# A change to a kernel

A Trainium2 kernel in raw Bass. Each change is traced through the code before it is run; then its result is given, and at the end why.

## The inputs

From the reference program:

~~~python
kernel_name = 'mk_macaron_d1_jaxref_r8_c68d62'
_drawn_inputs = setup_inputs
def setup_inputs(seed: int=0):
    np.random.seed(seed)
    _w = jnp.asarray
    def _L0_attn_setup():
        import jax, jax.numpy as jnp
        import numpy as np
        SHIFTS = (-32, -16, -4, -1, 1, 4, 16, 32)
        LN_EPS = 1e-05
        key = jax.random.key(seed)
        k_x, k_g, k_v, k_gm, k_bt = jax.random.split(key, 5)
        B, L, D = (4, 512, 128)
        n = len(SHIFTS) + 1
        scale = 1.0 / np.sqrt(D)
        x = jax.random.normal(k_x, (B, L, D), dtype=jnp.float32)
        gate_W = jax.random.normal(k_g, (n * D, D), dtype=jnp.float32) * scale
        value_W = jax.random.normal(k_v, (D, D), dtype=jnp.float32) * scale
        gamma = jnp.ones((D,), dtype=jnp.float32)
        beta = jnp.zeros((D,), dtype=jnp.float32)
        return {'x': x, 'gate_W': gate_W, 'value_W': value_W, 'gamma': gamma, 'beta': beta}
    _L0_attn_in = _L0_attn_setup()
    def _L0_ffn_setup():
        import jax, jax.numpy as jnp
        import numpy as np
        HIDDEN = 128
        NUM_EXPERTS = 8
        TOP_K = 2
        key = jax.random.key(seed)
        k_x, k_r, k_w1, k_w2 = jax.random.split(key, 4)
        x = jax.random.normal(k_x, (4, 256, HIDDEN), dtype=jnp.float32)
        router_w = jax.random.normal(k_r, (NUM_EXPERTS, HIDDEN), dtype=jnp.float32) * HIDDEN ** (-0.5)
        w1 = jax.random.normal(k_w1, (NUM_EXPERTS, HIDDEN, 2 * HIDDEN), dtype=jnp.float32) * HIDDEN ** (-0.5)
        w2 = jax.random.normal(k_w2, (NUM_EXPERTS, 2 * HIDDEN, HIDDEN), dtype=jnp.float32) * (2 * HIDDEN) ** (-0.5)
        return {'x': x, 'router_w': router_w, 'w1': w1, 'w2': w2}
    _L0_ffn_in = _L0_ffn_setup()
    _d = {'L0_attn_x': _L0_attn_in['x'], 'L0_attn_gate_W': _L0_attn_in['gate_W'], 'L0_attn_value_W': _L0_attn_in['value_W'], 'L0_attn_gamma': _L0_attn_in['gamma'], 'L0_attn_beta': _L0_attn_in['beta'], 'L0_ffn_router_w': _L0_ffn_in['router_w'], 'L0_ffn_w1': _L0_ffn_in['w1'], 'L0_ffn_w2': _L0_ffn_in['w2']}
    _x0 = _d['L0_attn_x']
    _d['L0_attn_x'] = jax.random.normal(jax.random.fold_in(jax.random.key(seed), 1), (4, 1024, 128), dtype=_x0.dtype)
    del _x0
    return _d
def setup_inputs(seed=0):
    import zlib
    import numpy as np
    out = dict(_drawn_inputs(seed))
    spreads = {'L0_attn_gamma': (1.0, 0.2), 'L0_attn_beta': (0.0, 0.1)}
    factors = {}
    for name, (base, spread) in spreads.items():
        noise = np.random.default_rng([zlib.crc32(name.encode()), seed]).standard_normal(out[name].shape)
        drawn = base * np.exp(spread * noise) if base else spread * noise
        out[name] = jnp.asarray(drawn.astype(out[name].dtype))
    for name, factor in factors.items():
        out[name] = (out[name] * factor).astype(out[name].dtype)
    return out
~~~

## The kernel

This version passes the check below. Parts that the changes do not touch are left out, as marked.

~~~python
from contextlib import ExitStack
import concourse.bass as bass
from concourse import mybir
F32 = mybir.dt.float32
F32R = mybir.dt.float32r
ALU = mybir.AluOpType
ACT = mybir.ActivationFunctionType
AX_X = mybir.AxisListType.X
P = 128
SHIFTS = (0, -32, -16, -4, -1, 1, 4, 16, 32)
LN_EPS = 1e-05
BELOW_ALL = -3.0e38
def macaron_program(nc, x_in, gate_W, value_W, gamma, beta, router_w, w1, w2, out):
    BATCH, SEQ, D = x_in.shape
    E, _, FF = w1.shape
    T = BATCH * SEQ
    BLK = 512
    TPB = BLK // P
    NB = T // BLK
    BPS = SEQ // BLK
    FH = FF // P
    NS = len(SHIFTS)
    U = NS + 1
    HALO = max(SHIFTS)
    LAG = 3
    HB = 4
    TPS = SEQ // P
    assert D == P and FH == 2 and BPS == 2 and E % HB == 0 and LAG < HB and E == 8
    MIXW_ROUNDS = (range(0, 4), range(4, 8), range(8, U))
    MIXW_STEPS = (0, 1, 4)
    POOL_UNITS = (2, 5, 8)
    DVE_UNITS = tuple(u for u in range(1, U) if u not in POOL_UNITS)
    NPU, NDU = len(POOL_UNITS), len(DVE_UNITS)
    x_tiles = x_in.rearrange("b s d -> (b s) d").rearrange("(n p) d -> p n d", p=P)
    out_tiles = out.rearrange("b s d -> (b s) d").rearrange("(n p) d -> p n d", p=P)
    def zero(n):
        return isinstance(n, int) and n == 0
    with ExitStack() as ctx:
        def sb(name, shape, dt=F32):
            return ctx.enter_context(nc.sbuf_tensor(name, shape, dt))
        def psum(name, shape):
            return ctx.enter_context(nc.psum_tensor(name, shape, F32))
        def sem(name):
            return ctx.enter_context(nc.semaphore(name))
# ... lines 45 to 56 left out
        scaled_h = sb("scaled_h", [P, HB, FH, BLK])
        h_hi = sb("h_hi", [P, HB, FH, BLK], F32R)
        h_lo = sb("h_lo", [P, HB, FH, BLK], F32R)
        pool_mix = sb("pool_mix", [P, 2, SEQ])
        v_pad = sb("v_pad", [P, 2, SEQ + 2 * HALO])
        mixed = sb("mixed", [P, SEQ])
        acc_d = sb("acc_d", [P, SEQ])
        z_mix = sb("z_mix", [P, TPS, D])
        xn_ffn = sb("xn_ffn", [P, TPB, D])
        xn_mix = sb("xn_mix", [P, TPB, D])
        yT = sb("yT", [P, BLK])
        wT = sb("wT", [P, 2, BLK], F32R)
        sel = sb("sel", [P, E, P], F32R)
        sel_raw = sb("sel_raw", [P, E, P])
        rt_raw = sb("rt_raw", [E, D])
        ident = sb("ident", [P, P])
        gamma_b = sb("gamma_b", [P, D])
# ... lines 74 to 86 left out
        rank = sb("rank", [P, TPB, E])
        top = sb("top", [P, 8, TPB])
        pick = sb("pick", [P, 6, TPB, E])
        w16 = sb("w16", [P, TPB, 2 * E])
        ps_up = psum("ps_up", [P, 2, FH, BLK])
        ps_out = psum("ps_out", [P, 2, BLK])
        ps_t = psum("ps_t", [P, TPB, P])
        ps_r = psum("ps_r", [P, BLK])
        ps_y, ps_w = ps_out[:, 0, :], ps_out[:, 1, :]
        logits = ps_r[:, :].rearrange("p (t c) -> p t c", c=P)[:, :, 0:E]
        w1_raw = scaled_h[:, 0:2, :, :].rearrange("p a k c -> p (a k c)").rearrange("p (e f) -> p e f", e=E)
        w2_raw = scaled_h[:, 2:4, :, :].rearrange("p a k c -> p (a k c)").rearrange("p (e k d) -> p e k d", e=E, k=FH)
        mix_raw = pool_mix[:, :, :].rearrange("p a c -> p (a c)")[:, 0:U * D].rearrange("p (u d) -> p u d", u=U)
        prod_d = [gelu_h[:, k, :, :].rearrange("p k c -> p (k c)") for k in range(2)]
        acc_p, prod_p = pool_mix[:, 0, :], pool_mix[:, 1, :]
        s_x0, s_x1, s_w1, s_w2, s_rt, s_mixw, s_gb = (sem(n) for n in ("x0_in", "x1_in", "w1_in", "w2_in", "rt_in", "mixw_in", "gb_in"))
        s_zero, s_const = sem("consts_cleared"), sem("consts_ready")
        s_sel, s_rank, s_pad = sem("sel_ready"), sem("rank_ready"), sem("rows_cleared")
        s_rtT, s_rts = sem("router_turned"), sem("router_split")
        s_w1h, s_w1l, s_w2h, s_w2l = (sem(n) for n in ("w1_hi_ready", "w1_lo_ready", "w2_hi_ready", "w2_lo_ready"))
        s_mixT, s_mixh, s_mixl = sem("mixw_turned"), sem("mixw_hi_ready"), sem("mixw_lo_ready")
# ... lines 108 to 110 left out
                    sem(f"{n}_{k}") for k in ("link", "stats_ready", "veps_ready", "rstd_ready", "xn_ready", "turned", "split"))
        nf, nm = Norm("ffn"), Norm("mix")
        s_xf, s_lgt = sem("xT_full_ready"), sem("logits_ready")
        s_tl, s_gap, s_tanh, s_w16, s_wt, s_wT = (sem(n) for n in ("top_link", "gap_ready", "tanh_ready", "w16_ready", "wT_turned", "wT_ready"))
        s_up, s_bc, s_gelu, s_scaled, s_hi, s_lo, s_down = (
            sem(n) for n in ("up_done", "weights_spread", "gelu_done", "scaled_done", "h_hi_done", "h_lo_done", "down_done"))
        s_yT, s_yt, s_xnew = sem("yT_copied"), sem("y_turned"), sem("x_updated")
        s_mm, s_v, s_gate, s_dg, s_pg, s_dl, s_pl = (
            sem(n) for n in ("mix_product_done", "value_copied", "gate_ready", "dve_gate_used", "pool_gate_used", "dve_mix_link", "pool_mix_link"))
        s_mixed, s_ot, s_ol, s_ostat, s_oveps, s_orstd, s_nb, s_z, s_zg, s_xb, s_xmix = (
            sem(n) for n in ("mixed_ready", "mixed_turned", "out_link", "out_stats_ready", "out_veps_ready",
                             "out_rstd_ready", "out_bias_ready", "z_ready", "z_gamma_ready", "x_beta_ready", "x_mixed"))
# ... lines 123 to 127 left out
        def xblk(b):
            return x_res[:, bass.ds(b * TPB, TPB), :]
        block = ctx.enter_context(nc.Block())
        @block.sync
        def _(sp):
            sp.dma_start(x_res[:, 0:TPB, :], x_tiles[:, 0:TPB, :]).then_inc(s_x0, 16)
            sp.dma_start(w1_raw, w1.rearrange("e d f -> d e f")).then_inc(s_w1, 16)
            sp.dma_start(rt_raw[:], router_w).then_inc(s_rt, 16)
            sp.dma_start(w2_raw, w2.rearrange("e (k p) d -> p e k d", p=P)).then_inc(s_w2, 16)
            sp.dma_start(mix_raw[:, 0:1, :], value_W.rearrange("(u e) d -> e u d", e=P)).then_inc(s_mixw, 16)
            sp.dma_start(mix_raw[:, 1:U, :], gate_W.rearrange("(u e) d -> e u d", e=P)).then_inc(s_mixw, 16)
            sp.dma_start(x_res[:, TPB:, :], x_tiles[:, TPB:, :]).then_inc(s_x1, 16)
            sp.dma_start(gamma_b[:], gamma.rearrange("(a d) -> a d", a=1).partition_broadcast(P)).then_inc(s_gb, 16)
            sp.dma_start(beta_b[:], beta.rearrange("(a d) -> a d", a=1).partition_broadcast(P)).then_inc(s_gb, 16)
            with sp.Fori(0, NB) as b:
                sp.wait_ge(s_xnew, b + NB + 1)
                sp.dma_start(out_tiles[:, bass.ds(b * TPB, TPB), :], xblk(b)).then_inc(s_out, 16)
            sp.wait_ge(s_out, 16 * NB)
        @block.tensor
        def _(pe):
            def turn_x(s, xn, n, free):
                pe.wait_ge(s.xn, n + 1)
                for sm, v in free:
                    pe.wait_ge(sm, v)
                for j in range(TPB):
                    t = pe.transpose(ps_t[:, j, :], xn[:, j, :], ident[:])
                t.then_inc(s.turned, 1)
            def router(n):
                pe.wait_ge(s_xf, n + 1)
                if not zero(n):
                    pe.wait_ge(s_wT, n)
                for j in range(TPB):
                    t = pe.matmul(ps_r[:, j * P:j * P + E], xT_full[:, j * P:(j + 1) * P], rtT[:], start=True, stop=True)
                t.then_inc(s_lgt, 1)
            def turn_weights(n):
                pe.wait_ge(s_w16, n + 1)
                for j in range(TPB):
                    t = pe.transpose(ps_r[0:2 * E, j * P:(j + 1) * P], w16[:, j, :], ident[:])
                t.then_inc(s_wt, 1)
            def up(b, e, g, warm):
                if warm:
                    pe.wait_ge(s_gelu, g - 1)
                for k in range(FH):
                    w = slice(k * P, (k + 1) * P)
                    pe.matmul(ps_up[:, e % 2, k, :], w1_hi[:, e, w], xT_hi[:, bass.ds(b, 1), :], start=True, stop=False)
                    pe.matmul(ps_up[:, e % 2, k, :], w1_hi[:, e, w], xT_lo[:, bass.ds(b, 1), :], start=False, stop=False)
                    t = pe.matmul(ps_up[:, e % 2, k, :], w1_lo[:, e, w], xT_hi[:, bass.ds(b, 1), :], start=False, stop=True)
                t.then_inc(s_up, 1)
            def spread(e, g, n, par):
                if e == 0:
                    pe.wait_ge(s_wT, n + 1)
                if not zero(g):
                    pe.wait_ge(s_scaled, g)
                pe.matmul(ps_w, sel[:, e, :], wT[:, bass.ds(par, 1), :], start=True, stop=True).then_inc(s_bc, 1)
            def down(e, g, n):
                pe.wait_ge(s_hi, g + 1)
                pe.wait_ge(s_lo, g + 1)
                if e == 0 and not zero(n):
                    pe.wait_ge(s_yT, n)
                for k in range(FH):
                    pe.matmul(ps_y, w2_hi[:, e, k, :], h_hi[:, e % HB, k, :], start=(e == 0 and k == 0), stop=False)
                    pe.matmul(ps_y, w2_lo[:, e, k, :], h_hi[:, e % HB, k, :], start=False, stop=False)
                    t = pe.matmul(ps_y, w2_hi[:, e, k, :], h_lo[:, e % HB, k, :], start=False, stop=(e == E - 1 and k == FH - 1))
                t.then_inc(s_down, 1)
            def turn_y(n, free):
                pe.wait_ge(s_yT, n + 1)
                for sm, v in free:
                    pe.wait_ge(sm, v)
                for j in range(TPB):
                    t = pe.transpose(ps_t[:, j, :], yT[:, j * P:(j + 1) * P], ident[:])
                t.then_inc(s_yt, 1)
            def ffn_block(layer, b, first, last, second=False):
                n = layer * NB + b
                cold = first and layer == 0
                for e in range(E):
                    g = n * E + e
                    if first and e == 0:
                        pe.wait_ge(nf.split, 2 * n + 2)
                    if cold and e % 2 == 0:
                        pe.wait_ge(s_w1l, e // 2 + 1)
                    if layer == 1 and first and e < 2:
                        pe.wait_ge(s_gate, BATCH * NS - 1 + e)
                    up(b, e, g, not (first and e < 2))
                    if first and e == 0:
                        turn_weights(n)
                    if cold and e in MIXW_STEPS:
                        turn_mix_weights(MIXW_STEPS.index(e))
                    if e >= LAG:
                        if cold and (e - LAG) % 2 == 0:
                            pe.wait_ge(s_w2l, (e - LAG) // 2 + 1)
                        down(e - LAG, g - LAG, n)
                    elif not first:
                        down(e - LAG + E, g - LAG, n - 1)
                    spread(e, g, n, b % 2)
                    if layer == 1 and first and e == 0:
                        turn_mixed(BATCH - 1)
                    if e == 2 and not last:
                        if cold:
# ... lines 226 to 236 left out
                        else:
                            free = [(nm.split, 2 * b - 2)] if layer == 0 else [(s_xnew, n - 1)]
                        turn_y(n - 1, free)
                    if e == 3 and not last:
                        router(n + 1)
                    if e == 6 and layer == 0 and not first:
                        turn_x(nm, xn_mix, b - 1, [(s_xnew, b)])
                    if e == 7 and not last:
                        turn_weights(n + 1)
            def ffn_layer(layer):
                ffn_block(layer, 0, True, False)
                if layer == 0:
                    ffn_block(layer, 1, False, False, second=True)
                with pe.Fori(2 - layer, NB - 1) as b:
                    ffn_block(layer, b, False, False)
                ffn_block(layer, NB - 1, False, True)
                n = layer * NB + NB - 1
                for e in range(E - LAG, E):
                    down(e, n * E + e, n)
                    if layer == 0 and e < E - 1:
                        mix_unit(0, e - (E - LAG), True)
                if layer == 1:
                    turn_y(n, [(s_xnew, n)])
            def turn_mix_weights(r):
                if r == 0:
                    pe.wait_ge(s_mixw, 32)
                elif r == 1:
                    pe.wait_ge(s_mixl, 1)
                else:
                    pe.wait_ge(nf.split, 4)
                for k, u in enumerate(MIXW_ROUNDS[r]):
                    t = pe.transpose(ps_t[:, k, :], mix_raw[:, u, :], ident[:])
                t.then_inc(s_mixT, 1)
            def turn_mixed(i):
                pe.wait_ge(s_mixed, i + 1)
                if not zero(i):
                    pe.wait_ge(s_z, i)
                for j in range(TPS):
                    t = pe.transpose(turned_mix(i, j), mixed[:, j * P:(j + 1) * P], ident[:])
                t.then_inc(s_ot, 1)
# ... lines 277 to 295 left out
            def mix_seq(i, first, last=False):
                for u in range(2 if first else 0, U):
                    if first and u == 3:
                        turn_y(NB - 1, [(nm.split, 2 * NB - 2)])
                    if last and u == 8:
                        turn_x(nf, xn_ffn, NB, [])
                    if last and u == 9:
                        router(NB)
                    mix_unit(i, u, first)
                    if u == 4 and not first:
                        turn_mixed(i - 1)
                if first:
                    turn_x(nm, xn_mix, NB - 1, [(s_xnew, NB)])
            pe.wait_ge(s_const, 1)
            pe.wait_ge(s_rt, 16)
            pe.transpose(ps_t[:, 0, 0:E], rt_raw[:], ident[0:E, 0:E]).then_inc(s_rtT, 1)
            turn_x(nf, xn_ffn, 0, [(s_rts, 1)])
            router(0)
            pe.wait_ge(s_sel, 1)
            ffn_layer(0)
            mix_seq(0, True)
            with pe.Fori(1, BATCH - 1) as i:
# ... lines 318 to 321 left out
        def _(act):
            def gap_tanh(n):
                act.wait_ge(s_gap, n + 1)
                act.activation(top[:, 5, :], top[:, 4, :], ACT.Tanh, scale=0.5).then_inc(s_tanh, 1)
            def norm_round(s, b, n):
                act.wait_ge(s.turned, n + 1)
                if s is nf:
                    if not zero(n):
                        act.wait_ge(s_lgt, n)
                    act.activation(xT_full[:], ps_t[:].rearrange("p t c -> p (t c)"), ACT.Copy).then_inc(s_xf, 1)
                act.activation(xT_hi[:, bass.ds(b, 1), :], ps_t[:], ACT.Copy).then_inc(s.split, 1)
            def weights_copy(n, par):
                if zero(n):
                    act.wait_ge(s_pad, 1)
                act.wait_ge(s_wt, n + 1)
                act.activation(wT[0:2 * E, bass.ds(par, 1), :], ps_r[0:2 * E, :], ACT.Copy).then_inc(s_wT, 1)
            def gelu(e, g, warm):
                act.wait_ge(s_up, g + 1)
                if warm:
                    act.wait_ge(s_scaled, g - 1)
                act.activation(gelu_h[:, e % 2, :, :], ps_up[:, e % 2, :, :], ACT.Gelu).then_inc(s_gelu, 1)
            def h_round(e, g, warm):
                act.wait_ge(s_scaled, g + 1)
                if warm:
                    act.wait_ge(s_down, g - HB + 1)
                act.activation(h_hi[:, e % HB, :, :], scaled_h[:, e % HB, :, :], ACT.Copy).then_inc(s_hi, 1)
            def y_copy(n):
                act.wait_ge(s_down, (n + 1) * E)
                if not zero(n):
                    act.wait_ge(s_yt, n)
                act.activation(yT[:], ps_y, ACT.Copy).then_inc(s_yT, 1)
            def ffn_block(layer, b, first, last):
                n = layer * NB + b
                cold = first and layer == 0
                for e in range(E):
                    g = n * E + e
                    if e == 0 and not first:
                        weights_copy(n, b % 2)
                    if e == 3 and not last:
                        norm_round(nf, b + 1, n + 1)
                    if e == LAG and not first:
# ... lines 363 to 367 left out
                    if layer == 1 and first and e < 2:
                        act.wait_ge(s_dl, BATCH * (NDU - 1) - 1 + e)
                    gelu(e, g, not (first and e < 2))
                    if first and e == 0:
                        weights_copy(n, 0)
                    if e == 6 and not last:
                        gap_tanh(n + 1)
                    if e >= 1:
                        h_round(e - 1, g - 1, not (cold and e - 1 < HB))
# ... lines 377 to 380 left out
            def ffn_layer(layer):
                ffn_block(layer, 0, True, False)
                with act.Fori(1, NB - 1) as b:
                    ffn_block(layer, b, False, False)
                ffn_block(layer, NB - 1, False, True)
                n = layer * NB + NB - 1
                h_round(E - 1, n * E + E - 1, True)
                if layer == 1:
                    y_copy(n)
# ... lines 390 to 420 left out
            def mix_seq(i, first, last=False):
                value_copy(i, first)
                for u in range(1, U):
                    gate(i, u, first)
                    if first and u == 1:
                        y_copy(NB - 1)
                    if not first and u == 7:
                        normalise_out(i - 1)
                    if last and u == 7:
                        norm_round(nf, 0, NB)
                if first:
                    norm_round(nm, NB - 1, NB - 1)
                if last:
                    gap_tanh(NB)
# ... lines 435 to 446 left out
        def _(dve):
            def norm_stats(s, w, xb, n):
                for j in range(TPB):
                    t = dve.bn_stats(stats[:, w, j, :], xb(j))
                t.then_inc(s.link, 1)
                dve.wait_ge(s.link, n + 1)
                dve.memset(wait_pad[:], 0.0)
                for j in range(TPB):
                    t = dve.bn_aggr(mv[:, w, j, :], stats[:, w, j, :])
                t.then_inc(s.stat, 1)
            def norm_apply(s, w, xb, xn, n):
                dve.wait_ge(s.rstd, n + 1)
                for j in range(TPB):
                    t = dve.tensor_scalar(xn[:, j, :], xb(j), mv[:, w, j, 0:1], rstd[:, w, j:j + 1], ALU.subtract, ALU.mult)
                t.then_inc(s.xn, 1)
            def norm_split(s, b, n):
                dve.wait_ge(s.split, 2 * n + 1)
                src = ps_t[:, :, :].rearrange("p j c -> p (j c)")
                hi = xT_hi[:, bass.ds(b, 1), :].rearrange("p a c -> p (a c)")
                lo = xT_lo[:, bass.ds(b, 1), :].rearrange("p a c -> p (a c)")
                dve.tensor_tensor(lo, src, hi.bitcast(F32), ALU.subtract).then_inc(s.split, 1)
            TOP_LINKS = 17
            def link(t, n, k):
                t.then_inc(s_tl, 1)
                dve.wait_ge(s_tl, TOP_LINKS * n + k)
            def spread_e(ap):
                return ap.unsqueeze(2).broadcast_to([P, TPB, E])
            def best(n):
                v1, r1, v2, r2, gap = (top[:, k, :] for k in range(5))
                k1, s1, lg2, k2, s2 = (pick[:, k, :, :] for k in range(5))
                dve.wait_ge(s_lgt, n + 1)
                link(dve.tensor_reduce(v1, logits, AX_X, ALU.max), n, 1)
                link(dve.tensor_tensor(k1, logits, spread_e(v1), ALU.is_equal), n, 2)
                link(dve.tensor_tensor(k1, k1, rank[:], ALU.mult), n, 3)
                link(dve.tensor_reduce(r1, k1, AX_X, ALU.max), n, 4)
                link(dve.tensor_tensor(s1, k1, spread_e(r1), ALU.is_equal), n, 5)
                link(dve.scalar_tensor_tensor(lg2, s1, BELOW_ALL, logits, ALU.mult, ALU.add), n, 6)
            def second_best(n):
                v1, r1, v2, r2, gap = (top[:, k, :] for k in range(5))
                k1, s1, lg2, k2, s2 = (pick[:, k, :, :] for k in range(5))
                link(dve.tensor_reduce(v2, lg2, AX_X, ALU.max), n, 7)
                dve.tensor_tensor(gap, v1, v2, ALU.subtract).then_inc(s_gap, 1)
                link(dve.tensor_tensor(k2, lg2, spread_e(v2), ALU.is_equal), n, 8)
                link(dve.tensor_tensor(k2, k2, rank[:], ALU.mult), n, 9)
                link(dve.tensor_reduce(r2, k2, AX_X, ALU.max), n, 10)
                link(dve.tensor_tensor(s2, k2, spread_e(r2), ALU.is_equal), n, 11)
            def expert_weights(n):
                th, wa, wb = (top[:, k, :] for k in (5, 6, 7))
                s1, s2, wsum = pick[:, 1, :, :], pick[:, 4, :, :], pick[:, 5, :, :]
                dve.wait_ge(s_tanh, n + 1)
                link(dve.tensor_scalar(wa, th, 0.25, 0.25, ALU.mult, ALU.add), n, 12)
                link(dve.tensor_scalar(wb, th, -0.25, 0.25, ALU.mult, ALU.add), n, 13)
                link(dve.tensor_tensor(s1, s1, spread_e(wa), ALU.mult), n, 14)
                link(dve.tensor_tensor(s2, s2, spread_e(wb), ALU.mult), n, 15)
                link(dve.tensor_tensor(wsum, s1, s2, ALU.add), n, 16)
                link(dve.tensor_copy(w16[:, :, 0:E].bitcast(F32R), wsum), n, 17)
                dve.tensor_tensor(w16[:, :, E:2 * E], wsum, w16[:, :, 0:E], ALU.subtract).then_inc(s_w16, 1)
            def mix_weights_rest(r):
                us = MIXW_ROUNDS[r]
                w = slice(us[0], us[-1] + 1)
                dve.wait_ge(s_mixh, r + 1)
                dve.tensor_tensor(mix_lo[:, w, :], ps_t[:, 0:len(us), :], mix_hi[:, w, :].bitcast(F32), ALU.subtract).then_inc(s_mixl, 1)
            def scale_h(e, g, warm):
                dve.wait_ge(s_gelu, g + 1)
                dve.wait_ge(s_bc, g + 1)
                if warm:
                    dve.wait_ge(s_lo, g - HB + 1)
                w = ps_w.unsqueeze(1).broadcast_to([P, FH, BLK])
                dve.tensor_tensor(scaled_h[:, e % HB, :, :], gelu_h[:, e % 2, :, :], w, ALU.mult).then_inc(s_scaled, 1)
            def residual(b, n):
                dve.wait_ge(s_yt, n + 1)
                dve.tensor_tensor(xblk(b), ps_t[:], xblk(b), ALU.add).then_inc(s_xnew, 1)
            def xtile(b):
                return lambda j: x_res[:, bass.ds(b * TPB + j, 1), :].rearrange("p a d -> p (a d)")
            def ffn_block(layer, b, first, last):
                n = layer * NB + b
                cold = first and layer == 0
                for e in range(E):
# ... lines 525 to 528 left out
                        dve.wait_ge(s_w2l, E // 2)
                    if layer == 1 and first and e == 0:
                        mix_stats(BATCH - 1)
                    scale_h(e, g, not (cold and e < HB))
                    if layer == 1 and first and e == 0:
                        mix_bias(BATCH - 1)
                    if not last:
                        if e == 0:
                            if cold:
                                dve.wait_ge(s_x1, 16)
                            norm_stats(nf, 0, xtile(b + 1), n + 1)
                        if e == 1:
                            norm_apply(nf, 0, xtile(b + 1), xn_ffn, n + 1)
                        if e == 2:
                            norm_split(nf, b + 1, n + 1)
                        if e == 4:
                            best(n + 1)
                    if e == 3 and not first:
                        residual(b - 1, n - 1)
                    if layer == 0 and not first:
                        if e == 3:
                            dve.wait_ge(s_xnew, n)
                            dve.memset(wait_pad[:], 0.0)
                            norm_stats(nm, 1, xtile(b - 1), b - 1)
                        if e == 5:
                            norm_apply(nm, 1, xtile(b - 1), xn_mix, b - 1)
                        if e == 7:
                            norm_split(nm, b - 1, b - 1)
                    if not last:
                        if e == 5:
                            second_best(n + 1)
                        if e == 6:
                            expert_weights(n + 1)
                    if cold and e in MIXW_STEPS:
                        mix_weights_rest(MIXW_STEPS.index(e))
                    if layer == 1 and first and e == 6:
                        mix_residual(BATCH - 1)
            def ffn_layer(layer):
                ffn_block(layer, 0, True, False)
                with dve.Fori(1, NB - 1) as b:
                    ffn_block(layer, b, False, False)
                ffn_block(layer, NB - 1, False, True)
                n = layer * NB + NB - 1
                if layer == 1:
                    residual(NB - 1, n)
            def gated(i, m, first):
                u = DVE_UNITS[m]
                if m == 0 and not first:
                    dve.wait_ge(s_mixed, i)
                if m > 2:
                    dve.wait_ge(s_dl, i * (NDU - 1) + m - 2)
                dve.wait_ge(s_gate, i * NS + u)
                v = v_pad[:, bass.ds(i % 2, 1), :].rearrange("p a c -> p (a c)")
                g = scaled_h[:, (u - 1) % HB, :, :].rearrange("p k c -> p (k c)")
                vs = v[:, HALO + SHIFTS[u - 1]:HALO + SHIFTS[u - 1] + SEQ]
                dve.tensor_tensor(prod_d[m % 2] if m else acc_d[:], g, vs, ALU.mult).then_inc(s_dg, 1)
            def add_gated(i, m):
                dve.wait_ge(s_dg, i * NDU + m + 1)
                if m > 1:
                    dve.wait_ge(s_dl, i * (NDU - 1) + m - 1)
                dve.tensor_tensor(acc_d[:], acc_d[:], prod_d[m % 2], ALU.add).then_inc(s_dl, 1)
            def mix_gates(i, first, last=False):
                dve.wait_ge(s_v, i + 1)
                gated(i, 0, first)
# ... lines 593 to 618 left out
                if first:
                    norm_split(nm, NB - 1, NB - 1)
                dve.wait_ge(s_dl, (i + 1) * (NDU - 1))
                dve.wait_ge(s_pl, (i + 1) * (NPU - 1))
                if not first:
                    dve.wait_ge(s_ot, i)
                dve.tensor_tensor(mixed[:], acc_d[:], acc_p, ALU.add).then_inc(s_mixed, 1)
                if not first:
                    mix_residual(i - 1)
            def mix_stats(i):
                dve.wait_ge(s_ot, i + 1)
                for j in range(TPS):
                    t = dve.bn_stats(stats_o[:, j, :], turned_mix(i, j))
                t.then_inc(s_ol, 1)
                dve.wait_ge(s_ol, i + 1)
                if not zero(i):
                    dve.wait_ge(s_z, i)
                dve.memset(wait_pad[:], 0.0)
                for j in range(TPS):
                    t = dve.bn_aggr(mv_o[:, j, :], stats_o[:, j, :])
                t.then_inc(s_ostat, 1)
            def mix_bias(i):
                dve.wait_ge(s_orstd, i + 1)
                dve.scalar_tensor_tensor(nbias_o[:], mv_o[:, :, 0], -1.0, rstd_o[:], ALU.mult, ALU.mult).then_inc(s_nb, 1)
            def mix_residual(i):
                dve.wait_ge(s_zg, i + 1)
                dve.wait_ge(s_xb, i + 1)
                xs = x_res[:, bass.ds(i * TPS, TPS), :]
                dve.tensor_tensor(xs, xs, z_mix[:], ALU.add).then_inc(s_xmix, 1)
            for e in range(E):
                t = dve.memset(rank[:, :, e:e + 1], float(E - e))
            t.then_inc(s_rank, 1)
            dve.memset(wT[:].bitcast(F32), 0.0).then_inc(s_pad, 1)
            dve.wait_ge(s_x0, 16)
            norm_stats(nf, 0, lambda j: x_res[:, j, :], 0)
            dve.wait_ge(s_rtT, 1)
            dve.tensor_copy(rtT[:], ps_t[:, 0, 0:E]).then_inc(s_rts, 1)
            norm_apply(nf, 0, lambda j: x_res[:, j, :], xn_ffn, 0)
            dve.wait_ge(s_w2, 16)
            dve.tensor_copy(w2_hi[:], w2_raw).then_inc(s_w2h, 1)
            norm_split(nf, 0, 0)
            dve.wait_ge(s_const, 2)
            dve.tensor_copy(sel[:], sel_raw[:]).then_inc(s_sel, 1)
            dve.wait_ge(s_rank, 1)
            best(0)
            second_best(0)
# ... lines 665 to 672 left out
        def _(pool):
            def norm_rstd(s, w, n):
                pool.wait_ge(s.stat, n + 1)
                pool.tensor_tensor(veps[:, w, :], mv[:, w, :, 1], eps_c[:, 0:TPB], ALU.add).then_inc(s.veps, 1)
                pool.wait_ge(s.veps, n + 1)
                pool.tensor_tensor(rstd[:, w, :], veps[:, w, :], m_half[:, 0:TPB], ALU.pow).then_inc(s.rstd, 1)
# ... lines 679 to 700 left out
            def ffn_layer(layer):
                ffn_block(layer, 0, True, False)
                with pool.Fori(1, NB - 1) as b:
                    ffn_block(layer, b, False, False)
                ffn_block(layer, NB - 1, False, True)
# ... lines 706 to 729 left out
            def add_beta(i):
                xs = x_res[:, bass.ds(i * TPS, TPS), :]
                pool.tensor_tensor(xs, xs, beta_b[:].unsqueeze(1).broadcast_to([P, TPS, D]), ALU.add).then_inc(s_xb, 1)
            def out_rstd(i):
                pool.wait_ge(s_ostat, i + 1)
                pool.tensor_tensor(veps_o[:], mv_o[:, :, 1], eps_c[:], ALU.add).then_inc(s_oveps, 1)
                pool.wait_ge(s_oveps, i + 1)
                pool.tensor_tensor(rstd_o[:], veps_o[:], m_half[:], ALU.pow).then_inc(s_orstd, 1)
            def times_gamma(i):
                pool.wait_ge(s_z, i + 1)
                pool.tensor_tensor(z_mix[:], z_mix[:], gamma_b[:].unsqueeze(1).broadcast_to([P, TPS, D]), ALU.mult).then_inc(s_zg, 1)
            pool.memset(ident[:], 0.0)
            pool.memset(sel_raw[:], 0.0)
            pool.memset(eps_c[:], LN_EPS)
            pool.memset(m_half[:], -0.5).then_inc(s_zero, 1)
            pool.wait_ge(s_zero, 1)
            pool.affine_select(out=ident[:], in_=ident[:], compare_op=ALU.not_equal, fill=1.0,
                               base=0, pattern=[[-1, P]], channel_multiplier=1).then_inc(s_const, 1)
            norm_rstd(nf, 0, 0)
            for k in range(2):
                if k:
                    pool.wait_ge(s_zero, 2)
                t = pool.affine_select(out=sel_raw[:], in_=sel_raw[:], compare_op=ALU.not_equal, fill=1.0,
                                       base=-k * E, pattern=[[-1, E], [0, P]], channel_multiplier=1)
                t.then_inc(s_const if k else s_zero, 1)
            for c in range(0, E, 2):
                if c in (0, 2):
                    pool.wait_ge(s_w1h, 1 + c // 2)
                pool.tensor_tensor(w1_lo[:, c:c + 2, :], w1_raw[:, c:c + 2, :], w1_hi[:, c:c + 2, :].bitcast(F32),
                                   ALU.subtract).then_inc(s_w1l, 1)
            pool.wait_ge(s_w2h, 1)
            for c in range(0, E, 2):
                pool.tensor_tensor(w2_lo[:, c:c + 2, :, :], w2_raw[:, c:c + 2, :, :], w2_hi[:, c:c + 2, :, :].bitcast(F32),
                                   ALU.subtract).then_inc(s_w2l, 1)
            ffn_layer(0)
            pool.wait_ge(s_gb, 32)
# ... lines 766 to 770 left out
_INS = ['L0_attn_x', 'L0_attn_gate_W', 'L0_attn_value_W', 'L0_attn_gamma', 'L0_attn_beta', 'L0_ffn_router_w', 'L0_ffn_w1', 'L0_ffn_w2']
def kernel(**inputs):
# ... lines 773 to 778 left out
    for name in _INS:
        a = _np.ascontiguousarray(inputs[name])
        arrays[f"in_{name}_dram"] = a
        args.append(nc.dram_tensor(f"in_{name}_dram", a.shape, _mybir.dt.from_np(a.dtype), kind="ExternalInput").ap())
    shape = arrays["in_L0_attn_x_dram"].shape
    args.append(nc.dram_tensor("out_0_dram", shape, _mybir.dt.float32, kind="ExternalOutput").ap())
# ... lines 785 to 788 left out
~~~

## The check

Each version is built for the chip and then run in the instruction-level simulator with its race detector on. The run must end, and the outputs must be finite and agree with the reference within bounds. A version can fail by a data race, a semaphore race, a deadlock, NaN or inf, wrong values, a read of memory that it has not written, or a refusal by the build. The simulator fills memory that was never written with NaN and refuses most reads of bytes that still belong to an earlier tile.

## Change 1, to the kernel above

~~~diff
--- before.py
+++ after.py
@@ -57,17 +57,13 @@
         scaled_h = sb("scaled_h", [P, HB, FH, BLK])
         h_hi = sb("h_hi", [P, HB, FH, BLK], F32R)
         h_lo = sb("h_lo", [P, HB, FH, BLK], F32R)
-        pool_mix = sb("pool_mix", [P, 2, SEQ])
+        w_all = sb("w_all", [P, 2, E, BLK])
         v_pad = sb("v_pad", [P, 2, SEQ + 2 * HALO])
-        mixed = sb("mixed", [P, SEQ])
-        acc_d = sb("acc_d", [P, SEQ])
         z_mix = sb("z_mix", [P, TPS, D])
         xn_ffn = sb("xn_ffn", [P, TPB, D])
         xn_mix = sb("xn_mix", [P, TPB, D])
         yT = sb("yT", [P, BLK])
-        wT = sb("wT", [P, 2, BLK], F32R)
-        sel = sb("sel", [P, E, P], F32R)
-        sel_raw = sb("sel_raw", [P, E, P])
+        wT = sb("wT", [E, BLK])
         rt_raw = sb("rt_raw", [E, D])
         ident = sb("ident", [P, P])
         gamma_b = sb("gamma_b", [P, D])
@@ -87,21 +83,23 @@
         rank = sb("rank", [P, TPB, E])
         top = sb("top", [P, 8, TPB])
         pick = sb("pick", [P, 6, TPB, E])
-        w16 = sb("w16", [P, TPB, 2 * E])
         ps_up = psum("ps_up", [P, 2, FH, BLK])
         ps_out = psum("ps_out", [P, 2, BLK])
         ps_t = psum("ps_t", [P, TPB, P])
         ps_r = psum("ps_r", [P, BLK])
-        ps_y, ps_w = ps_out[:, 0, :], ps_out[:, 1, :]
+        ps_y = ps_out[:, 0, :]
         logits = ps_r[:, :].rearrange("p (t c) -> p t c", c=P)[:, :, 0:E]
         w1_raw = scaled_h[:, 0:2, :, :].rearrange("p a k c -> p (a k c)").rearrange("p (e f) -> p e f", e=E)
         w2_raw = scaled_h[:, 2:4, :, :].rearrange("p a k c -> p (a k c)").rearrange("p (e k d) -> p e k d", e=E, k=FH)
+        odd = w_all[:, 1, :, :].rearrange("p e c -> p (e c)")
+        pool_mix = odd[:, 0:2 * SEQ].rearrange("p (a c) -> p a c", a=2)
+        mixed, acc_d = odd[:, 2 * SEQ:3 * SEQ], odd[:, 3 * SEQ:4 * SEQ]
         mix_raw = pool_mix[:, :, :].rearrange("p a c -> p (a c)")[:, 0:U * D].rearrange("p (u d) -> p u d", u=U)
         prod_d = [gelu_h[:, k, :, :].rearrange("p k c -> p (k c)") for k in range(2)]
         acc_p, prod_p = pool_mix[:, 0, :], pool_mix[:, 1, :]
         s_x0, s_x1, s_w1, s_w2, s_rt, s_mixw, s_gb = (sem(n) for n in ("x0_in", "x1_in", "w1_in", "w2_in", "rt_in", "mixw_in", "gb_in"))
         s_zero, s_const = sem("consts_cleared"), sem("consts_ready")
-        s_sel, s_rank, s_pad = sem("sel_ready"), sem("rank_ready"), sem("rows_cleared")
+        s_rank = sem("rank_ready")
         s_rtT, s_rts = sem("router_turned"), sem("router_split")
         s_w1h, s_w1l, s_w2h, s_w2l = (sem(n) for n in ("w1_hi_ready", "w1_lo_ready", "w2_hi_ready", "w2_lo_ready"))
         s_mixT, s_mixh, s_mixl = sem("mixw_turned"), sem("mixw_hi_ready"), sem("mixw_lo_ready")
@@ -111,9 +109,10 @@
                     sem(f"{n}_{k}") for k in ("link", "stats_ready", "veps_ready", "rstd_ready", "xn_ready", "turned", "split"))
         nf, nm = Norm("ffn"), Norm("mix")
         s_xf, s_lgt = sem("xT_full_ready"), sem("logits_ready")
-        s_tl, s_gap, s_tanh, s_w16, s_wt, s_wT = (sem(n) for n in ("top_link", "gap_ready", "tanh_ready", "w16_ready", "wT_turned", "wT_ready"))
-        s_up, s_bc, s_gelu, s_scaled, s_hi, s_lo, s_down = (
-            sem(n) for n in ("up_done", "weights_spread", "gelu_done", "scaled_done", "h_hi_done", "h_lo_done", "down_done"))
+        s_tl, s_gap, s_tanh, s_wsum, s_wt, s_wT = (sem(n) for n in ("top_link", "gap_ready", "tanh_ready", "weights_ready", "wT_turned", "wT_ready"))
+        s_rows = [sem(f"weights_spread_{k}") for k in range(E // 2)]
+        s_up, s_gelu, s_scaled, s_hi, s_lo, s_down = (
+            sem(n) for n in ("up_done", "gelu_done", "scaled_done", "h_hi_done", "h_lo_done", "down_done"))
         s_yT, s_yt, s_xnew = sem("yT_copied"), sem("y_turned"), sem("x_updated")
         s_mm, s_v, s_gate, s_dg, s_pg, s_dl, s_pl = (
             sem(n) for n in ("mix_product_done", "value_copied", "gate_ready", "dve_gate_used", "pool_gate_used", "dve_mix_link", "pool_mix_link"))
@@ -139,9 +138,30 @@
             sp.dma_start(x_res[:, TPB:, :], x_tiles[:, TPB:, :]).then_inc(s_x1, 16)
             sp.dma_start(gamma_b[:], gamma.rearrange("(a d) -> a d", a=1).partition_broadcast(P)).then_inc(s_gb, 16)
             sp.dma_start(beta_b[:], beta.rearrange("(a d) -> a d", a=1).partition_broadcast(P)).then_inc(s_gb, 16)
-            with sp.Fori(0, NB) as b:
+            def spread_weights(n, par):
+                half = w_all[:, bass.ds(par, 1), :, :]
+                sp.wait_ge(s_wT, n + 1)
+                if isinstance(n, int) and n in (1, NB + 1):
+                    sp.wait_ge(s_mixT, len(MIXW_ROUNDS))
+                    if n > NB:
+                        sp.wait_ge(s_ot, BATCH)
+                for k in range(E // 2):
+                    for e in (2 * k, 2 * k + 1):
+                        sp.dma_start(half[:, :, e, :], wT[e:e + 1, :].unsqueeze(1).broadcast_to([1, P, BLK])).then_inc(s_rows[k], 16)
+            def store(b):
                 sp.wait_ge(s_xnew, b + NB + 1)
                 sp.dma_start(out_tiles[:, bass.ds(b * TPB, TPB), :], xblk(b)).then_inc(s_out, 16)
+            spread_weights(0, 0)
+            spread_weights(1, 1)
+            with sp.Fori(2, NB) as b:
+                spread_weights(b, b % 2)
+            spread_weights(NB, 0)
+            spread_weights(NB + 1, 1)
+            with sp.Fori(2, NB) as b:
+                store(b - 2)
+                spread_weights(NB + b, b % 2)
+            for b in (NB - 2, NB - 1):
+                store(b)
             sp.wait_ge(s_out, 16 * NB)
         @block.tensor
         def _(pe):
@@ -160,9 +180,9 @@
                     t = pe.matmul(ps_r[:, j * P:j * P + E], xT_full[:, j * P:(j + 1) * P], rtT[:], start=True, stop=True)
                 t.then_inc(s_lgt, 1)
             def turn_weights(n):
-                pe.wait_ge(s_w16, n + 1)
+                pe.wait_ge(s_wsum, n + 1)
                 for j in range(TPB):
-                    t = pe.transpose(ps_r[0:2 * E, j * P:(j + 1) * P], w16[:, j, :], ident[:])
+                    t = pe.transpose(ps_r[0:E, j * P:(j + 1) * P], pick[:, 5, j, :], ident[:])
                 t.then_inc(s_wt, 1)
             def up(b, e, g, warm):
                 if warm:
@@ -173,12 +193,6 @@
                     pe.matmul(ps_up[:, e % 2, k, :], w1_hi[:, e, w], xT_lo[:, bass.ds(b, 1), :], start=False, stop=False)
                     t = pe.matmul(ps_up[:, e % 2, k, :], w1_lo[:, e, w], xT_hi[:, bass.ds(b, 1), :], start=False, stop=True)
                 t.then_inc(s_up, 1)
-            def spread(e, g, n, par):
-                if e == 0:
-                    pe.wait_ge(s_wT, n + 1)
-                if not zero(g):
-                    pe.wait_ge(s_scaled, g)
-                pe.matmul(ps_w, sel[:, e, :], wT[:, bass.ds(par, 1), :], start=True, stop=True).then_inc(s_bc, 1)
             def down(e, g, n):
                 pe.wait_ge(s_hi, g + 1)
                 pe.wait_ge(s_lo, g + 1)
@@ -210,6 +224,8 @@
                     up(b, e, g, not (first and e < 2))
                     if first and e == 0:
                         turn_weights(n)
+                    if e == 3 and not last:
+                        router(n + 1)
                     if cold and e in MIXW_STEPS:
                         turn_mix_weights(MIXW_STEPS.index(e))
                     if e >= LAG:
@@ -218,8 +234,8 @@
                         down(e - LAG, g - LAG, n)
                     elif not first:
                         down(e - LAG + E, g - LAG, n - 1)
-                    spread(e, g, n, b % 2)
-                    if layer == 1 and first and e == 0:
+                    if layer == 1 and first and e == 1:
+                        pe.wait_ge(s_wT, NB + 1)
                         turn_mixed(BATCH - 1)
                     if e == 2 and not last:
                         if cold:
@@ -237,11 +253,9 @@
                         else:
                             free = [(nm.split, 2 * b - 2)] if layer == 0 else [(s_xnew, n - 1)]
                         turn_y(n - 1, free)
-                    if e == 3 and not last:
-                        router(n + 1)
                     if e == 6 and layer == 0 and not first:
                         turn_x(nm, xn_mix, b - 1, [(s_xnew, b)])
-                    if e == 7 and not last:
+                    if e == 5 and not last:
                         turn_weights(n + 1)
             def ffn_layer(layer):
                 ffn_block(layer, 0, True, False)
@@ -311,7 +325,6 @@
             pe.transpose(ps_t[:, 0, 0:E], rt_raw[:], ident[0:E, 0:E]).then_inc(s_rtT, 1)
             turn_x(nf, xn_ffn, 0, [(s_rts, 1)])
             router(0)
-            pe.wait_ge(s_sel, 1)
             ffn_layer(0)
             mix_seq(0, True)
             with pe.Fori(1, BATCH - 1) as i:
@@ -330,11 +343,12 @@
                         act.wait_ge(s_lgt, n)
                     act.activation(xT_full[:], ps_t[:].rearrange("p t c -> p (t c)"), ACT.Copy).then_inc(s_xf, 1)
                 act.activation(xT_hi[:, bass.ds(b, 1), :], ps_t[:], ACT.Copy).then_inc(s.split, 1)
-            def weights_copy(n, par):
-                if zero(n):
-                    act.wait_ge(s_pad, 1)
+            def weights_copy(n):
                 act.wait_ge(s_wt, n + 1)
-                act.activation(wT[0:2 * E, bass.ds(par, 1), :], ps_r[0:2 * E, :], ACT.Copy).then_inc(s_wT, 1)
+                if not zero(n):
+                    for rows in s_rows:
+                        act.wait_ge(rows, 32 * n)
+                act.activation(wT[:], ps_r[0:E, :], ACT.Copy).then_inc(s_wT, 1)
             def gelu(e, g, warm):
                 act.wait_ge(s_up, g + 1)
                 if warm:
@@ -355,8 +369,8 @@
                 cold = first and layer == 0
                 for e in range(E):
                     g = n * E + e
-                    if e == 0 and not first:
-                        weights_copy(n, b % 2)
+                    if e == 6 and not last:
+                        weights_copy(n + 1)
                     if e == 3 and not last:
                         norm_round(nf, b + 1, n + 1)
                     if e == LAG and not first:
@@ -369,8 +383,8 @@
                         act.wait_ge(s_dl, BATCH * (NDU - 1) - 1 + e)
                     gelu(e, g, not (first and e < 2))
                     if first and e == 0:
-                        weights_copy(n, 0)
-                    if e == 6 and not last:
+                        weights_copy(n)
+                    if e == 5 and not last:
                         gap_tanh(n + 1)
                     if e >= 1:
                         h_round(e - 1, g - 1, not (cold and e - 1 < HB))
@@ -465,7 +479,7 @@
                 hi = xT_hi[:, bass.ds(b, 1), :].rearrange("p a c -> p (a c)")
                 lo = xT_lo[:, bass.ds(b, 1), :].rearrange("p a c -> p (a c)")
                 dve.tensor_tensor(lo, src, hi.bitcast(F32), ALU.subtract).then_inc(s.split, 1)
-            TOP_LINKS = 17
+            TOP_LINKS = 15
             def link(t, n, k):
                 t.then_inc(s_tl, 1)
                 dve.wait_ge(s_tl, TOP_LINKS * n + k)
@@ -498,20 +512,19 @@
                 link(dve.tensor_scalar(wb, th, -0.25, 0.25, ALU.mult, ALU.add), n, 13)
                 link(dve.tensor_tensor(s1, s1, spread_e(wa), ALU.mult), n, 14)
                 link(dve.tensor_tensor(s2, s2, spread_e(wb), ALU.mult), n, 15)
-                link(dve.tensor_tensor(wsum, s1, s2, ALU.add), n, 16)
-                link(dve.tensor_copy(w16[:, :, 0:E].bitcast(F32R), wsum), n, 17)
-                dve.tensor_tensor(w16[:, :, E:2 * E], wsum, w16[:, :, 0:E], ALU.subtract).then_inc(s_w16, 1)
+                dve.tensor_tensor(wsum, s1, s2, ALU.add).then_inc(s_wsum, 1)
             def mix_weights_rest(r):
                 us = MIXW_ROUNDS[r]
                 w = slice(us[0], us[-1] + 1)
                 dve.wait_ge(s_mixh, r + 1)
                 dve.tensor_tensor(mix_lo[:, w, :], ps_t[:, 0:len(us), :], mix_hi[:, w, :].bitcast(F32), ALU.subtract).then_inc(s_mixl, 1)
-            def scale_h(e, g, warm):
+            def scale_h(e, g, n, par, warm):
                 dve.wait_ge(s_gelu, g + 1)
-                dve.wait_ge(s_bc, g + 1)
+                if e % 2 == 0:
+                    dve.wait_ge(s_rows[e // 2], 32 * (n + 1))
                 if warm:
                     dve.wait_ge(s_lo, g - HB + 1)
-                w = ps_w.unsqueeze(1).broadcast_to([P, FH, BLK])
+                w = w_all[:, bass.ds(par, 1), e, :].broadcast_to([P, FH, BLK])
                 dve.tensor_tensor(scaled_h[:, e % HB, :, :], gelu_h[:, e % 2, :, :], w, ALU.mult).then_inc(s_scaled, 1)
             def residual(b, n):
                 dve.wait_ge(s_yt, n + 1)
@@ -529,24 +542,23 @@
                         dve.wait_ge(s_w2l, E // 2)
                     if layer == 1 and first and e == 0:
                         mix_stats(BATCH - 1)
-                    scale_h(e, g, not (cold and e < HB))
+                    if e == 0 and not last:
+                        if cold:
+                            dve.wait_ge(s_x1, 16)
+                        norm_stats(nf, 0, xtile(b + 1), n + 1)
+                    scale_h(e, g, n, b % 2, not (cold and e < HB))
                     if layer == 1 and first and e == 0:
                         mix_bias(BATCH - 1)
-                    if not last:
-                        if e == 0:
-                            if cold:
-                                dve.wait_ge(s_x1, 16)
-                            norm_stats(nf, 0, xtile(b + 1), n + 1)
-                        if e == 1:
-                            norm_apply(nf, 0, xtile(b + 1), xn_ffn, n + 1)
-                        if e == 2:
-                            norm_split(nf, b + 1, n + 1)
-                        if e == 4:
-                            best(n + 1)
+                    if e == 1 and not last:
+                        norm_apply(nf, 0, xtile(b + 1), xn_ffn, n + 1)
+                    if e == 2 and not last:
+                        norm_split(nf, b + 1, n + 1)
                     if e == 3 and not first:
                         residual(b - 1, n - 1)
+                    if e == 3 and not last:
+                        best(n + 1)
                     if layer == 0 and not first:
-                        if e == 3:
+                        if e == 4:
                             dve.wait_ge(s_xnew, n)
                             dve.memset(wait_pad[:], 0.0)
                             norm_stats(nm, 1, xtile(b - 1), b - 1)
@@ -554,11 +566,9 @@
                             norm_apply(nm, 1, xtile(b - 1), xn_mix, b - 1)
                         if e == 7:
                             norm_split(nm, b - 1, b - 1)
-                    if not last:
-                        if e == 5:
-                            second_best(n + 1)
-                        if e == 6:
-                            expert_weights(n + 1)
+                    if e == 4 and not last:
+                        second_best(n + 1)
+                        expert_weights(n + 1)
                     if cold and e in MIXW_STEPS:
                         mix_weights_rest(MIXW_STEPS.index(e))
                     if layer == 1 and first and e == 6:
@@ -581,12 +591,12 @@
                 v = v_pad[:, bass.ds(i % 2, 1), :].rearrange("p a c -> p (a c)")
                 g = scaled_h[:, (u - 1) % HB, :, :].rearrange("p k c -> p (k c)")
                 vs = v[:, HALO + SHIFTS[u - 1]:HALO + SHIFTS[u - 1] + SEQ]
-                dve.tensor_tensor(prod_d[m % 2] if m else acc_d[:], g, vs, ALU.mult).then_inc(s_dg, 1)
+                dve.tensor_tensor(prod_d[m % 2] if m else acc_d, g, vs, ALU.mult).then_inc(s_dg, 1)
             def add_gated(i, m):
                 dve.wait_ge(s_dg, i * NDU + m + 1)
                 if m > 1:
                     dve.wait_ge(s_dl, i * (NDU - 1) + m - 1)
-                dve.tensor_tensor(acc_d[:], acc_d[:], prod_d[m % 2], ALU.add).then_inc(s_dl, 1)
+                dve.tensor_tensor(acc_d, acc_d, prod_d[m % 2], ALU.add).then_inc(s_dl, 1)
             def mix_gates(i, first, last=False):
                 dve.wait_ge(s_v, i + 1)
                 gated(i, 0, first)
@@ -622,7 +632,7 @@
                 dve.wait_ge(s_pl, (i + 1) * (NPU - 1))
                 if not first:
                     dve.wait_ge(s_ot, i)
-                dve.tensor_tensor(mixed[:], acc_d[:], acc_p, ALU.add).then_inc(s_mixed, 1)
+                dve.tensor_tensor(mixed, acc_d, acc_p, ALU.add).then_inc(s_mixed, 1)
                 if not first:
                     mix_residual(i - 1)
             def mix_stats(i):
@@ -648,7 +658,6 @@
             for e in range(E):
                 t = dve.memset(rank[:, :, e:e + 1], float(E - e))
             t.then_inc(s_rank, 1)
-            dve.memset(wT[:].bitcast(F32), 0.0).then_inc(s_pad, 1)
             dve.wait_ge(s_x0, 16)
             norm_stats(nf, 0, lambda j: x_res[:, j, :], 0)
             dve.wait_ge(s_rtT, 1)
@@ -657,8 +666,6 @@
             dve.wait_ge(s_w2, 16)
             dve.tensor_copy(w2_hi[:], w2_raw).then_inc(s_w2h, 1)
             norm_split(nf, 0, 0)
-            dve.wait_ge(s_const, 2)
-            dve.tensor_copy(sel[:], sel_raw[:]).then_inc(s_sel, 1)
             dve.wait_ge(s_rank, 1)
             best(0)
             second_best(0)
@@ -739,19 +746,12 @@
                 pool.wait_ge(s_z, i + 1)
                 pool.tensor_tensor(z_mix[:], z_mix[:], gamma_b[:].unsqueeze(1).broadcast_to([P, TPS, D]), ALU.mult).then_inc(s_zg, 1)
             pool.memset(ident[:], 0.0)
-            pool.memset(sel_raw[:], 0.0)
             pool.memset(eps_c[:], LN_EPS)
             pool.memset(m_half[:], -0.5).then_inc(s_zero, 1)
             pool.wait_ge(s_zero, 1)
             pool.affine_select(out=ident[:], in_=ident[:], compare_op=ALU.not_equal, fill=1.0,
                                base=0, pattern=[[-1, P]], channel_multiplier=1).then_inc(s_const, 1)
             norm_rstd(nf, 0, 0)
-            for k in range(2):
-                if k:
-                    pool.wait_ge(s_zero, 2)
-                t = pool.affine_select(out=sel_raw[:], in_=sel_raw[:], compare_op=ALU.not_equal, fill=1.0,
-                                       base=-k * E, pattern=[[-1, E], [0, P]], channel_multiplier=1)
-                t.then_inc(s_const if k else s_zero, 1)
             for c in range(0, E, 2):
                 if c in (0, 2):
                     pool.wait_ge(s_w1h, 1 + c // 2)
~~~

### Trace

1. The diff, in order.
- Buffers: `w_all [P,2,E,BLK]` is new (32 KiB per partition). `pool_mix`, `mixed` and `acc_d` become views of its half 1. `wT` becomes `[E,BLK]` F32. `sel`, `sel_raw`, `w16` and `ps_w` go.
- Semaphores: `s_sel`, `s_pad`, `s_bc` go, `s_w16` becomes `s_wsum`, and `s_rows[0..3]` are new.
- SP: `spread_weights` DMAs are added and the stores are interleaved with them.
- PE: `spread` goes, `turn_weights` transposes `pick[:,5]` and moves to e==5, `router` moves up, and `turn_mixed(BATCH-1)` moves to e==1.
- ACT: `weights_copy` moves to e==6 of the block before, and `gap_tanh` to e==5.
- DVE: `TOP_LINKS` is 15, `scale_h` reads `w_all`, and norm and routing steps are reordered.
- Pool: the `sel_raw` work goes.

2. Space. Removed: 8+4+4+4+4+4 KiB plus 256 B. Added: 32+2 KiB. Growth is 5.75 KiB. The allocation lines 45-56 and 74-86 are partly unseen, so sizes come from use. `x_res`, `xT_hi`, `xT_lo`: 49152 B. Four weight splits: 32768. `mix_hi/lo`: 10240. `xT_full`: 2048. `gelu_h`: 8192. `scaled_h`, `h_hi`, `h_lo`: 49152. `v_pad`: 8704. `z_mix`, two `xn`, `yT`, `wT`: 12288. `w_all`: 32768. These make 205312. Four 512 B tables give 207360, and small tiles add about 1900, so about 209260. The Trainium skill's SBUF page gives about 208 KiB usable (212992 B). It fits by about 3.6 KiB, unless unseen tiles are larger than their uses suggest.

3. Is the broadcast DMA legal? The source is `wT[e:e+1, :].unsqueeze(1).broadcast_to([1, P, BLK])`: one partition, step 0 over 128, 512 contiguous. The destination `half[:, :, e, :]` is [128,1,512]. Both hold 65536 elements. The source's later dim has step 0, so it does not step partitions, and the DMA page of the Trainium skill lets a source repeat. The two shapes place the size-1 dim differently, and whether the builder equates them is not printed. This remains a small risk.

4. Can `s_rows[k]` be met by the wrong increments? Each n adds two DMAs of 16, so 32. `scale_h` waits for `32 * (n + 1)`, the whole sum. Spread n+1 needs `s_wT >= n+2`, and `weights_copy(n+1)` first waits for every `rows` at 32*(n+1). Thus no DMA of n+1 is in flight while n is short. The same wait protects `wT` against overwrite. For n=0 nothing is pending; for n=1 the value is 32, for n=8 256. Clean.

5. Is a half of `w_all` overwritten under its readers? Spread n reuses block n-2's half. Its chain is `s_wT`, `s_wt`, `s_wsum` from `expert_weights(n)`, which DVE runs at e==4 of block n-1, after every `scale_h` of block n-2. For n=8 the readers are block 6's, further back still. NB=8 is even, so `b % 2` agrees in both layers.

6. Aliases in half 1, layer 0. `mix_raw` lies there and spread 1 writes it. SP waits `s_mixT >= 3`; the last transpose round is at PE e==4 of block 0. Those transposes are the reads, and the loads were awaited by `pe.wait_ge(s_mixw, 32)`. Mix sequence 0 then writes `acc_p` on Pool: a gate value comes only after ACT's `h_round(E - 1, ...)`, which waits for the last `s_scaled`. The gate and Pool lines are partly left out, but the printed DVE `gated` waits on `s_gate`, and Pool must consume gate values too. `acc_d` and `mixed` are written by DVE after that `s_gate` wait.

7. Aliases at layer 1. Spread 9 waits `s_ot >= BATCH`, meaning `turn_mixed(3)` has read `mixed`; `mixed` itself was formed after the `s_dl` and `s_pl` totals. Spread 8 uses half 0, which has no alias. Clean.

8. Does moving `turn_mixed(3)` to e==1 deadlock? DVE stands at `mix_stats(3)` before `scale_h(0)`. PE goes through `up(0)`, `turn_weights(8)` and `up(1)` (waiting `s_gate` 36, not warm), then `s_wT >= 9`. That comes from ACT after `gelu(0)`, whose wait is `s_dl` at 4*(6-1-0)... the constant needs correcting: units 1..9 less 2, 5, 8 leave NDU=6, so the wait is 4*5-1=19, all mix work. None needs `scale_h(0)`. `weights_copy(8)` also waits for spread 7, long issued. No cycle. `turned_mix` and `normalise_out` are left out; the added `s_wT` wait retains the ordering the removed `spread(0)` gave.

9. Middle block, DVE e==4 now runs `second_best` and `expert_weights`, waiting for `s_tanh` from ACT e==5 after `gelu(5)`. `gelu(5)` needs `s_scaled` through e=3 and `up(5)`. PE before it runs `router` and `down(0)` at e==3 and `down(1)` at e==4, which need h pieces 0 and 1 only. Then PE e==5 `turn_weights` gets `s_wsum`, and ACT e==6 `weights_copy` gets `s_wt`. `h_round(4)` before it needs `scale_h(4)`, ahead of `expert_weights` on DVE. No cycle.

10. `router(n+1)` at e==3 precedes `down(0)`. It needs `s_xf`, from ACT's `norm_round` at e==3 before the lines that follow, and `s_wT >= n+1`, already met in the previous block (in block 0, after `gelu(0)`). DVE `best` at e==3 needs that router; `residual` before it needs `turn_y`, whose own `free` choice for a non-last block is left out. Bank `ps_r`: `best` finishes reading logits at link 6, `turn_weights` follows `s_wsum`, and the next router follows the ACT copy. No PSUM overlap.

11. Does the removed `spread` take a needed wait? It held `s_scaled >= g` on PE. `up` has its own `s_gelu`, `down` has `s_hi` and `s_lo`, and `ps_y` has `s_yT`. `turn_x(nm, ...)` has `(s_xnew, b)`. The printed users do not lean on it.

12. Links: 6 in `best`, 5 in `second_best`, 4 in `expert_weights`, total 15. `wsum` follows link 15. Its next overwrite is behind `s_lgt`, hence behind `s_wT` and the transpose that read it. The transpose fills `ps_r[0:E]` in all 512 columns, so `wT` is fully written and nothing reads missing rows; dropping the zero fill is harmless.

13. DVE `norm_stats` before `scale_h(0)`: block 0 waits `s_x1`, a plain DMA. `mv` of the former block was consumed by its `norm_apply`, and `stats` by the `bn_aggr` calls of its `norm_stats`. Moving mix stats to e==4 needs `h_rest(0)` through `scale_h(4)`; Pool's order is left out.

14. SP order: for b=2, `store(0)` waits `s_xnew` 9, met at e==3 of layer-1 block 1, before `s_wT` 11 at e==6. For b=7, `store(5)` waits 14, met in block 6 likewise. The final two stores and `16 * NB` match eight stores. `s_const` and `s_zero` have no remaining printed wait for 2.

15. Weighing. No printed race, cycle, or wrong value remains. The riskiest access is spread 9 and spread 1 writing half 1 over the mix views, closed by `sp.wait_ge(s_ot, BATCH)` and `sp.wait_ge(s_mixT, len(MIXW_ROUNDS))`. Residual doubts are the space margin, the DMA shapes and the left-out lines. The forecast is a pass.

Verdict before the run: it passes the check (chance of passing: 77 in 100).

### Result

The version passed the check.

## Why change 1 passed

A near version failed with a data race:

~~~text
PsumBankConflict: PSUM bank conflict (core 0): PE WRITE(ps_r) and the earlier Activation READ(ps_r) both use PSUM bank 7, partitions 0-31, and nothing orders them: the earlier instruction is Activation instruction #258 and engine PE is only synchronized with Activation instructions through #256.
Prior Instruction I-2156 : ACT Activation wait:S[weights_spread_3]>=256 out=[dt.float32@wT_set:[[512, 8], [1, 512]]] in=[dt.float32@ps_r_set:[[512, 8], [1, 512]], 0, 1, 0] func=ActivationFunctionType.Copy  update:S[wT_ready]++1
[cut]
~~~

From that version to this one:

~~~diff
--- before.py
+++ after.py
@@ -236,4 +236,5 @@
                         down(e - LAG + E, g - LAG, n - 1)
                     if layer == 1 and first and e == 1:
+                        pe.wait_ge(s_wT, NB + 1)
                         turn_mixed(BATCH - 1)
                     if e == 2 and not last:
~~~

The easiest place to break was the handover of `ps_r` at the start of layer 1. `weights_copy(8)` reads `ps_r[0:E, :]` on ACT after `gelu(0)`, because of `if first and e == 0`. Shortly after, PE issues `turn_mixed(BATCH - 1)`.

Before the change, `spread(0)` stood between them, and its `if e == 0: pe.wait_ge(s_wT, n + 1)` with n = 8 held PE until that copy had finished. The change removes `spread`, and the new `pe.wait_ge(s_wT, NB + 1)`, that is 9, takes over the wait. The ninth `s_wT` increment is the one on that copy.

The near version lacks only this line. Its message names a PE write of `ps_r` in bank 7 against an ACT read whose wait is `S[weights_spread_3]>=256`. Since 32 * 8 = 256, the reader is `weights_copy(8)`. The writer's id is cut and `turned_mix` is left out. Likely the writer is a transpose of `turn_mixed(3)`, the only call that the added wait directly precedes.

The rule comes from the message, and the Trainium skill's PSUM page agrees: PE and ACT must not touch one bank and quadrant unordered. The `s_rows` counts hold as printed, by the 32 * n waits, and the DMA writes over the mix views are held by the `s_mixT` and `s_ot` waits; Pool's own writes to those views rest on lines left out.

On a chip. No chip run of this version is shown, and a pass in the simulator leaves that open.

The trace in hindsight. The forecast was right. Step 8 decided it: it saw that the added wait replaces the one in `spread(0)`. It did not name `ps_r`, since `turned_mix` is left out.

Step 10 is false for n = 8: "already met in the previous block (in block 0, after `gelu(0)`)". For n = 8 the copy also comes after `gelu(0)`, in layer 1's first block, and that is where the near version raced.

Step 11 goes wrong by omission: it names only the `s_scaled >= g` wait of `spread`, so "The printed users do not lean on it" leaves out its `s_wT` wait. `turn_mixed(BATCH - 1)` leaned on the `s_wT` wait in `spread(0)`, as the near run shows.

Step 15 ranked the `w_all` views as riskiest; no run shows a fault there. Step 6 guessed at Pool's gate waits. The pass settles, for the checker, the DMA shapes of step 3 and the space margin of step 2.

To carry over. When a block that held a semaphore wait is removed, check which later instructions on that engine were ordered by it, including reuse of the same PSUM bank in a layer's first block, and whether a wait of equal value still precedes them.
